# A change to a kernel

A Trainium2 kernel in raw Bass. Each change is traced through the code before it is run; then its result is given, and at the end why.

## The inputs

From the reference program:

~~~python
kernel_name = 'mk_gnn_preln_d2_gnn_r8_6b074a'
~~~

The reference program's inputs, by name, type and shape:

~~~text
x: float32 [1250, 512]
src: int32 [21250]
dst: int32 [21250]
edge_attr_128: float32 [21250, 128]
L0_gnn_Wl0: float32 [512, 512]
L0_gnn_bl0: float32 [512]
L0_gnn_Wr0: float32 [512, 512]
L0_gnn_Wl1: float32 [512, 512]
L0_gnn_bl1: float32 [512]
L0_gnn_Wr1: float32 [512, 512]
L1_gnn_W1: float32 [512, 640]
L1_gnn_b1: float32 [512]
L1_gnn_W2: float32 [512, 512]
L1_gnn_b2: float32 [512]
L1_gnn_W_ih: float32 [1536, 512]
L1_gnn_W_hh: float32 [1536, 512]
L1_gnn_b_ih: float32 [1536]
L1_gnn_b_hh: float32 [1536]
L1_gnn_gamma: float32 [512]
L1_gnn_beta: float32 [512]
L1_gnn_run_mean: float32 [512]
L1_gnn_run_var: float32 [512]
~~~

## The kernel

This version passes the check below. Parts that the changes do not touch are left out, as marked.

~~~python
import concourse.bass as bass
from concourse import mybir
from contextlib import ExitStack
P = 128
N = 1250
D = 512
ED = 128
E = 21250
NT = -(-N // P)
NP = NT * P
LAST = N - (NT - 1) * P
KC = D // P
ET = -(-E // P)
FULL = E // P
TAIL = E - FULL * P
U = 3
TC = 172
ROWS2 = ET - P
# ... lines 19 to 27 stand in the diff
    if _n:
        JOBS.append(("g", _n - 1))
# ... lines 30 to 47 left out
def build_gnn(nc, x, src, dst, edge_attr, Wl0, bl0, Wr0, Wl1, bl1, Wr1, W1, b1, W2, b2, W_ih, W_hh,
              b_ih, b_hh, gamma, beta, run_mean, run_var, out, p_table, h_stash, xh_stash):
    f32, f32r, f16, i32 = mybir.dt.float32, mybir.dt.float32r, mybir.dt.float16, mybir.dt.int32
    ALU, ACT, AX = mybir.AluOpType, mybir.ActivationFunctionType, mybir.AxisListType
    weight_rows = {"Wl0": Wl0, "Wr0": Wr0, "Wl1": Wl1, "Wr1": Wr1, "W1a": W1, "W2": W2}
    for g, gate in enumerate("rzn"):
        weight_rows["ih_" + gate] = W_ih[g * D:(g + 1) * D, :]
        weight_rows["hh_" + gate] = W_hh[g * D:(g + 1) * D, :]
    with ExitStack() as ctx:
        KB = 1024
# ... lines 58 to 63 left out
        class Part:
            def __init__(self, start, nbytes):
                self.at, self.end = start, start + nbytes
            def __call__(self, name, shape, dt):
                size = mybir.dt.size(dt)
                for s in shape[1:]:
                    size *= s
                size += (-size) % 32
                t = nc.alloc_sbuf_tensor_at(name, shape, dt, offset=self.at)
                self.at += size
                assert self.at <= self.end, (name, self.at - self.end)
                return t
        def part(nbytes):
            return Part(region(nbytes), nbytes)
        misc = part(13 * KB + KB // 4)
        ident = misc("ident", [P, P], f32)
        cntb = Part(misc.at, 5 * KB)("cntb", [P, NP], f32)
        iota = misc("iota", [P, NP], f32)
        srcI = misc("srcI", [P, TC], i32)
        dstF = misc("dstF", [P, TC], f32)
        tab = misc("tab", [1, 32], i32)
        ea_row = misc("ea_row", [1, TC], i32)
        cnt = misc("cnt", [P, NT], f32)
        rcnt = misc("rcnt", [P, NT], f32)
        bn6 = misc("bn6", [P, NT, 6], f32)
        mv = misc("mv", [P, NT, 2], f32)
        ln = misc("ln", [P, 6, NT], f32)
        rstd = misc("rstd", [P, NT], f32)
        shift = misc("shift", [P, NT], f32)
        w1b_at = misc.at
        W1b_hi = misc("W1b_hi", [P, D], f32r)
        W1b_lo = misc("W1b_lo", [P, D], f32r)
        W1b_done = Part(w1b_at, 4 * KB)
# ... lines 97 to 106 stand in the diff
        slot["E"] = (W1b_hi, W1b_lo)
# ... lines 108 to 122 stand in the diff
        src_i = rows("src_i", [P, 2, P], i32)
        real_i = rows("real_i", [P, P], i32)
# ... lines 125 to 135 left out
        line = rows("line", [1, 8, 32], f32)
# ... lines 137 to 139 left out
        RT_lo = late("RT_lo", [P, KC, NP], f32r)
        late_at = late.at
# ... lines 142 to 151 stand in the diff
        h2 = before("h2", [P, NT, D], f32)
        gru = Part(late_at, 30 * KB)
        slot["C"] = (gru("slotC_hi", [P, KC, D], f32r), gru("slotC_lo", [P, KC, D], f32r))
        ta = [gru(f"ta{j}", [P, D], f32) for j in range(2)]
        tb = [gru(f"tb{j}", [P, D], f32) for j in range(2)]
        tc = [gru(f"tc{j}", [P, D], f32) for j in range(2)]
# ... lines 158 to 163 stand in the diff
        ht = [tmps(f"ht{j}", [P, D], f32) for j in range(2)]
        va = [tmps(f"va{j}", [P, D], f32) for j in range(2)]
        za = [tmps(f"za{j}", [P, D], f32) for j in range(2)]
# ... lines 167 to 169 left out
        tf = [gates(f"tf{j}", [P, D], f32) for j in range(2)]
        bias = part(10 * KB)
# ... lines 172 to 175 left out
        G_b = bias("G_b", [P, D], f32)
        B_b = bias("B_b", [P, D], f32)
# ... lines 178 to 180 left out
        psA = [ctx.enter_context(nc.psum_tensor(f"psA{q}", [P, 3 * D], f32)) for q in range(2)]
        psT = [ctx.enter_context(nc.psum_tensor(f"psT{q}", [P, D], f32)) for q in range(2)]
        bank = [psA[b // 3][:, (b % 3) * D:(b % 3 + 1) * D] for b in range(6)]
        names = """idx_zero idx_loaded x_loaded const rows_f ends_made tables ends_bcast tile_tables
# ... lines 185 to 195 stand in the diff
        h_loaded = [ctx.enter_context(nc.semaphore(f"s_h_loaded{j}")) for j in range(2)]
        xh_loaded = [ctx.enter_context(nc.semaphore(f"s_xh_loaded{j}")) for j in range(2)]
        out_stored = [ctx.enter_context(nc.semaphore(f"s_out_stored{j}")) for j in range(2)]
        block = ctx.enter_context(nc.Block())
        def chunk_visits(eng, c):
            base = eng.value_load(tab[0:1, c:c + 1], min_val=-U * 700, max_val=ET)
            v0 = eng.value_load(tab[0:1, 16 + c:17 + c], min_val=1, max_val=700)
            v1 = eng.value_load(tab[0:1, 17 + c:18 + c], min_val=2, max_val=700)
            return base, v0, v1
        def first_tile(eng, v, base):
            return nc.s_assert_within(eng.snap(v * U + base), 0, TC - U,
                                      skip_runtime_bounds_check_because="the tile tables bound the visits")
        @block.sync
        def _(sp):
# ... lines 210 to 217 left out
            sp.dma_start(real_i[0:FULL - P, :], dst[P * P:FULL * P].rearrange("(t p) -> t p", p=P))\
              .then_inc(S["idx_loaded"], 16)
            sp.dma_start(real_i[FULL - P:FULL - P + 1, :], dst[E - P:E].unsqueeze(0)).then_inc(S["idx_loaded"], 16)
            def stage_weights(w):
                if STAGED.index(w):
                    sp.wait_ge(S["tr_pe"], LAST_JOB[STAGED[STAGED.index(w) - 1]] + 1)
# ... lines 224 to 230 stand in the diff
            sp.dma_start(b2col[:, :], b2.rearrange("(k p) -> p k", p=P), allow_slow_non_contiguous=True)\
              .then_inc(S["bias_loaded"], 16)
            for w in STAGED[1:5]:
                stage_weights(w)
            stage_weights("W2")
# ... lines 236 to 263 stand in the diff
                sp.sem_inc(S["sp_gate"], 1)
                for j in range(U):
                    sp.dma_start(ea[j][:, :], edge_attr[0:P, :]).then_inc(ea_loaded[j], 16)
# ... lines 267 to 290 left out
        def _(pool):
            chain = [0]
            def link(ins):
                chain[0] += 1
                ins.then_inc(S["pool_chain"], 1)
                pool.wait_ge(S["pool_chain"], chain[0])
# ... lines 297 to 315 left out
            pool.memset(ones16[:, :], 1.0)
            pool.memset(zeros16[:, :], 0.0).then_inc(S["const"], 1)
# ... lines 318 to 345 stand in the diff
            for j in range(U):
                pool.wait_ge(S["q_used"], end * U + (j + 1))
                pool.sem_inc(S["gate"], 1)
# ... lines 349 to 351 left out
            for n in range(NT):
# ... lines 353 to 355 left out
                pool.tensor_tensor(ta[n % 2][:, :], ta[n % 2][:, :], bin_b[:, :], ALU.add).then_inc(S["n_bias"], 1)
            for n in range(NT):
                pool.wait_ge(S["n_made"], n + 1)
                pool.wait_ge(h_loaded[n % 2], 16 * (n // 2 + 1))
                if n >= 2:
# ... lines 361 to 374 stand in the diff
            def hi_part(name, k):
# ... lines 376 to 382 stand in the diff
                    o = W1b_hi[:, :]
# ... lines 384 to 393 stand in the diff
                else:
# ... lines 395 to 417 stand in the diff
                act.wait_ge(S["z_made"], n + 1)
                if n >= 2:
                    act.wait_ge(S["tr_pe"], JOB[("g", n - 2)] + 1)
                act.activation(ht[n % 2][:, :], za[n % 2][:, :], ACT.Relu).then_inc(S["g_made"], 1)
                if n:
                    hi_part("g", n - 1)
            hi_part("g", NT - 1)
            for n in range(NT):
# ... lines 426 to 446 stand in the diff
            def hi_of_edges(v):
                act.wait_ge(S["ea_T"], v + 1)
                act.wait_ge(S["q_done"], U * v)
                act.activation(eaT_hi[:, :, :], bank[5][:, 0:U * P].rearrange("p (j e) -> p j e", j=U),
                               ACT.Copy).then_inc(S["ea_hi"], 1)
# ... lines 452 to 459 stand in the diff
            for c in range(NT):
                base, v0, v1 = chunk_visits(act, c)
                with act.Fori(v0, v1) as v:
                    hi_of_edges(v + 2)
                    relu_messages(v + 1)
                act.wait_ge(S["R_done"], c + 1)
# ... lines 466 to 471 stand in the diff
            for n in range(KC):
                hi_part("hh_r", n)
# ... lines 474 to 498 left out
        def _(dve):
            chain = [0]
            def link(ins):
                chain[0] += 1
                ins.then_inc(S["dve_chain"], 1)
                dve.wait_ge(S["dve_chain"], chain[0])
# ... lines 505 to 532 left out
            dve.tensor_copy(srcI[:, :], psT[0][:, 256:256 + TC])
            dve.tensor_copy(srcF[:, :], psT[0][:, 256:256 + TC]).then_inc(S["tile_tables"], 1)
# ... lines 535 to 540 stand in the diff
            link(dve.tensor_copy(line[0:1, 3, 16:16 + NT], line_i[0:1, 1, 0:NT]))
            for k in range(4):
# ... lines 543 to 549 left out
            def ln_finish(k):
                dve.tensor_scalar(ln[:, 0, :], mv[:, :, 1], EPS, None, ALU.add).then_inc(S["ln_stats"], 1)
                dve.wait_ge(S["ln_sqrt"], k + 1)
                link(dve.reciprocal(ln[:, 2, :], ln[:, 1, :]))
                link(dve.tensor_tensor(ln[:, 3, :], ln[:, 2, :], ln[:, 2, :], ALU.mult))
                link(dve.tensor_tensor(ln[:, 4, :], ln[:, 3, :], ln[:, 0, :], ALU.mult))
                link(dve.tensor_scalar(ln[:, 5, :], ln[:, 4, :], -0.5, 1.5, ALU.mult, ALU.add))
# ... lines 557 to 588 stand in the diff
                    hi, lo = W1b_hi[:, :], W1b_lo[:, :]
# ... lines 590 to 596 stand in the diff
            dve.wait_ge(S["tab_ready"], 1)
            dve.wait_ge(S["tile_tables"], 1)
            for c in range(NT):
                base, v0, v1 = chunk_visits(dve, c)
                with dve.Fori(v0, v1) as v:
# ... lines 602 to 619 stand in the diff
                    dve.wait_ge(S["g_made"], n - 1)
                link(dve.tensor_tensor(va[n % 2][:, :], bank[4 + n % 2], (bl0_b, bl1_b)[layer][:, :], ALU.add))
                dve.scalar_tensor_tensor(za[n % 2][:, :], bank[2 + n % 2], rcnt[:, n:n + 1], va[n % 2][:, :],
                                         ALU.mult, ALU.add).then_inc(S["z_made"], 1)
            for n in range(NT):
# ... lines 625 to 627 left out
                if n:
                    lo_part("g", n - 1)
            lo_part("g", NT - 1)
# ... lines 631 to 645 stand in the diff
                lo_part("W2", k)
            ln_finish(1)
# ... lines 648 to 658 left out
            def lo_of_edges(v):
                dve.wait_ge(S["ea_hi"], v)
                dve.tensor_tensor(eaT_lo[:, :, :], bank[5][:, 0:U * P].rearrange("p (j e) -> p j e", j=U),
                                  eaT_hi[:, :, :].bitcast(f32), ALU.subtract).then_inc(S["ea_lo"], 1)
            def add_gathered(v):
                for j in range(U):
# ... lines 665 to 675 stand in the diff
            for c in range(NT):
                base, v0, v1 = chunk_visits(dve, c)
                with dve.Fori(v0, v1) as v:
                    t = first_tile(dve, v, base)
                    dve.wait_ge(S["summed"], v * U + U)
                    for j in range(U):
                        last = dve.tensor_scalar(hot[j][:, :], iota[:, c * P:(c + 1) * P],
# ... lines 683 to 686 left out
                if c:
                    lo_part("R", c - 1)
            lo_part("R", NT - 1)
# ... lines 690 to 699 stand in the diff
                last = dve.tensor_copy(cntb[:, q * D:q * D + w], bank[q][:, 0:w])
            last.then_inc(S["cntb_out"], 1)
# ... lines 702 to 749 left out
            def z_finish(n):
                dve.wait_ge(S["z_gate"], n + 1)
                dve.wait_ge(S["z_diff"], n + 1)
                dve.tensor_tensor(tb[n % 2][:, :], tb[n % 2][:, :], td[n % 2][:, :], ALU.mult)\
                   .then_inc(S["z_mul"], 1)
# ... lines 755 to 761 stand in the diff
                   .then_inc(S["z_out"], 1)
# ... lines 763 to 771 left out
        def _(pe):
# ... lines 773 to 787 left out
            def job(name, k):
                j = JOB[(name, k)]
                if j >= 2:
                    pe.wait_ge(S["tr_lo"], j - 1)
                if name in STAGED and k == 0:
                    pe.wait_ge(S["staged"], 16 * (STAGED.index(name) + 1))
                for b in range(KC):
                    if name == "h" or name == "g":
                        i = ht[k % 2][:, b * P:(b + 1) * P]
                    elif name == "h2":
                        i = h2[:, k, b * P:(b + 1) * P]
                    elif name == "R":
                        i = Rtmp[k % 2][:, b * P:(b + 1) * P]
                    elif name == "W1b":
                        i = stage[:, b, D:D + ED]
                    else:
                        i = stage[:, b, k * P:(k + 1) * P]
                    last = pe.transpose(psT[j % 2][:, b * P:(b + 1) * P], i, ident[:, :])
                last.then_inc(S["tr_pe"], 1)
            def product(o, lhs, rhs, start=True, stop=True):
                for kc in range(KC):
                    for p, (a, b) in enumerate(((0, 0), (0, 1), (1, 0))):
                        last = pe.matmul(o, lhs[a](kc), rhs[b](kc), start=start and kc == 0 and p == 0,
# ... lines 811 to 817 stand in the diff
            pe.wait_ge(S["tab_ready"], 1)
            pe.wait_ge(S["const"], 2)
# ... lines 820 to 825 stand in the diff
                A = psA[c % 2]
                for q in range(3):
                    pe.matmul(A[:, q * D:(q + 1) * D], zeros16[:, 0:P], zeros16[:, :], start=True, stop=False)
                base, v0, v1 = chunk_visits(pe, c)
# ... lines 830 to 835 stand in the diff
                        pe.matmul(A[:, NP:NP + 1], hot_dst[j][:, :], ones16[:, :], start=False, stop=False)\
                          .then_inc(S["hot_used"], 1)
# ... lines 838 to 867 stand in the diff
                product_sv(0, n)
# ... lines 869 to 905 left out
            def multiply_edges(v):
                pe.wait_ge(S["ea_lo"], v + 1)
                for j in range(U):
                    pe.wait_ge(S["q_used"], v * U + (j + 1))
                    pe.matmul(bank[j], eaT_hi[:, j, :], W1b_hi[:, :], start=True, stop=False)
                    pe.matmul(bank[j], eaT_hi[:, j, :], W1b_lo[:, :], start=False, stop=False)
# ... lines 912 to 918 stand in the diff
            pe.sem_inc(S["q_done"], U)
# ... lines 920 to 926 stand in the diff
            for c in range(NT):
                if c >= 2:
                    pe.wait_ge(S["R_out"], c - 1)
                R = bank[3 + c % 2]
                pe.matmul(R, zeros[:, 0:P], zeros[:, :], start=True, stop=False)
                base, v0, v1 = chunk_visits(pe, c)
                with pe.Fori(v0, v1) as v:
                    multiply_edges(v + 1)
                    transpose_edges(v + 2)
# ... lines 936 to 942 stand in the diff
                    job("R", c - 1)
            pe.wait_ge(S["R_out"], NT)
# ... lines 945 to 951 stand in the diff
            w2 = slot[SLOT["W2"]]
# ... lines 953 to 998 left out
def kernel(**inputs):
# ... lines 1000 to 1005 left out
    for name in _INS:
        a = _np.ascontiguousarray(inputs[name])
        arrays[f"in_{name}"] = a
        args.append(nc.dram_tensor(f"in_{name}", a.shape, _mybir.dt.from_np(a.dtype), kind="ExternalInput").ap())
    f32 = _mybir.dt.float32
    args.append(nc.dram_tensor("out_0", (N, D), f32, kind="ExternalOutput").ap())
    args.append(nc.dram_tensor("p_table", (NP, D), f32, kind="Internal").ap())
    args.append(nc.dram_tensor("h_stash", (P, NT, D), f32, kind="Internal").ap())
    args.append(nc.dram_tensor("xh_stash", (P, NT, D), f32, kind="Internal").ap())
# ... lines 1015 to 1017 left out
~~~

## The check

Each version is built for the chip and then run in the instruction-level simulator with its race detector on. The run must end, and the outputs must be finite and agree with the reference within bounds. A version can fail by a data race, a semaphore race, a deadlock, NaN or inf, wrong values, a read of memory that it has not written, or a refusal by the build. The simulator fills memory that was never written with NaN and refuses most reads of bytes that still belong to an earlier tile. The race detector takes semaphore waits and drains, with what follows from them, as order. Queue order serves between TensorE's matmuls and transposes, except in the row-tile case below; on another engine it does not order a compute instruction's write after an earlier compute instruction's read, whatever the distance. It also counts as data races, when nothing orders them, two engines on one PSUM bank and 32-partition quadrant, reads included; two matmuls from different row tiles of one tiling mode into one bank and quadrant; and two Pool instructions in which different Q7 cores both read or both write the same 16 partitions, the cores being counted from each operand's start partition. A wait on an engine's compute instruction covers its earlier compute instructions. Most reads of SBUF or PSUM bytes last written under another tensor's name are refused, padding included.

## Change 1, to the kernel above

~~~diff
--- before.py
+++ after.py
@@ -19,9 +19,11 @@
 EPS = 1e-5
 JOBS = []
 for _c in range(NT):
-    JOBS.append(("h", _c))
-    if _c < 8:
+    if _c < 2 * KC:
         JOBS.append((("Wl0", "Wr0")[_c // KC], _c % KC))
+    if _c:
+        JOBS.append(("h", _c - 1))
+JOBS.append(("h", NT - 1))
 for _n in range(NT):
     if _n < KC:
         JOBS.append(("Wl1", _n))
@@ -97,10 +99,13 @@
         bin_b = W1b_done("bin_b", [P, D], f32)
         bhn_b = W1b_done("bhn_b", [P, D], f32)
         b2col = misc("b2col", [P, KC], f32)
-        idx = [misc(f"idx{j}", [P, 1], i32) for j in range(U)]
+        idx = misc("idx", [P, U], i32)
+        sums = misc("sums", [P, 3, NT], f32)
         feat = part(40 * KB)
-        hT_hi = feat("hT_hi", [P, KC, NP], f32r)
-        hT_lo = feat("hT_lo", [P, KC, NP], f32r)
+        feat_at = feat.at
+        hT_hi = feat("hT_hi", [P, NT, D], f32r)
+        hT_lo = feat("hT_lo", [P, NT, D], f32r)
+        x1 = Part(feat_at, 20 * KB)("x1", [P, NT, D], f32)
         slots = part(32 * KB)
         slot = {s: (slots(f"slot{s}_hi", [P, KC, D], f32r), slots(f"slot{s}_lo", [P, KC, D], f32r))
                 for s in "AB"}
@@ -108,15 +113,19 @@
         stage = part(10 * KB)("stage", [P, KC, D + ED], f32)
         big = region(70 * KB)
         sage = Part(big, 70 * KB)
+        at_at = sage.at
         AT = sage("AT", [P, NT, NP], f32)
+        AT_r = Part(at_at, 50 * KB)("AT_r", [P, NT, NP], f32r)
         u_at = sage.at
-        u = sage("u", [P, NT, D], f32)
+        u_hi = sage("u_hi", [P, NT, D], f32r)
+        u_all = Part(u_at, 20 * KB)("u_all", [P, NT, D], f32)
         hots = Part(u_at, 20 * KB)
         hot_src = [hots(f"hot_src{j}", [P, NP], f16) for j in range(U)]
         hot_dst = [hots(f"hot_dst{j}", [P, P], f16) for j in range(U)]
         iota16 = hots("iota16", [P, NP], f16)
         srcF = hots("srcF", [P, TC], f32)
         ones16 = hots("ones16", [P, 1], f16)
+        dcol = hots("dcol", [P, U], f32)
         zeros16 = hots("zeros16", [P, D], f16)
         rows = Part(big, 50 * KB)
         dst_i = rows("dst_i", [P, 2, P], i32)
@@ -142,10 +151,12 @@
         edge = Part(late_at, 30 * KB)
         gathered = [edge(f"gathered{j}", [P, D], f32) for j in range(U)]
         msg = [edge(f"msg{j}", [P, D], f32) for j in range(U)]
+        msg_hi = edge("msg_hi", [P, D], f32r)
+        msg_lo = edge("msg_lo", [P, D], f32r)
         ea = [edge(f"ea{j}", [P, ED], f32) for j in range(U)]
         eaT_hi = edge("eaT_hi", [P, U, P], f32r)
         eaT_lo = edge("eaT_lo", [P, U, P], f32r)
-        hot = [edge(f"hot{j}", [P, P], f32) for j in range(U)]
+        hot = [edge(f"hot{j}", [P, P], f32r if j == 0 else f32) for j in range(U)]
         Rtmp = [edge(f"Rtmp{j}", [P, D], f32) for j in range(2)]
         zeros = edge("zeros", [P, D], f16)
         before = Part(big, 20 * KB)
@@ -158,6 +169,7 @@
         xs = part(20 * KB)
         x_at = xs.at
         xt = xs("xt", [P, NT, D], f32)
+        u_lo = Part(x_at, 20 * KB)("u_lo", [P, NT, D], f32r)
         rn = Part(x_at, 20 * KB)("rn", [P, NT, D], f32)
         tmps = part(12 * KB)
         tmp_at = tmps.at
@@ -185,11 +197,13 @@
             reach_made reach_T tab_ready hot_ready hot_used counts_done counts_out counts_in ln_stats ln_sqrt ln_ready
             h_made staged tr_pe tr_hi tr_lo u_done u_out sv_done sv_read z_made g_made x1_made
             h2_made p_done p_made xh_made h_stored xh_stored bias_loaded bias_sqrt bias_made
+            dst_made dcol_made idx_free msg_lo u_lo u_whole sums_made
             ea_T ea_hi ea_lo q_done q_used msg_made hot_made summed gate idx_made
             R_done R_out diag_made cntb_done cntb_out agg_done agg_f agg_hi agg_lo
             r_done r_sum r_made n_done n_hn n_mul n_bias n_sum n_made z_done z_sum z_gate z_diff z_mul
-            z_new z_scaled z_out dve_chain act_chain pool_chain sp_gate gate_bias n_bias_loaded""".split()
+            z_base z_out dve_chain act_chain pool_chain sp_gate gate_bias n_bias_loaded""".split()
         S = {n: ctx.enter_context(nc.semaphore("s_" + n)) for n in names}
+        x_again = [ctx.enter_context(nc.semaphore(f"s_x_again{j}")) for j in range(2)]
         p_stored = [ctx.enter_context(nc.semaphore(f"s_p_stored{j}")) for j in range(2)]
         ea_loaded = [ctx.enter_context(nc.semaphore(f"s_ea_loaded{j}")) for j in range(U)]
         p_gathered = [ctx.enter_context(nc.semaphore(f"s_p_gathered{j}")) for j in range(U)]
@@ -224,7 +238,9 @@
                 rows_of = weight_rows[w]
                 sp.dma_start(stage[:, :, 0:rows_of.shape[1]], rows_of.rearrange("(b p) k -> p b k", p=P))\
                   .then_inc(S["staged"], 16)
+            sp.wait_ge(S["idx_loaded"], 16 * 8)
             stage_weights("Wl0")
+            sp.wait_ge(S["x_loaded"], 32)
             for t, a in ((bl0_b, bl0), (bl1_b, bl1), (b1_b, b1), (G_b, run_var), (B_b, beta),
                          (za[0], gamma), (za[1], run_mean)):
                 sp.dma_start(t[:, :], a.partition_broadcast(P)).then_inc(S["bias_loaded"], 16)
@@ -236,28 +252,28 @@
             for n in range(NT):
                 sp.wait_ge(S["p_made"], n + 1)
                 sp.dma_start(p_table[n * P:(n + 1) * P, :], va[n % 2][:, :]).then_inc(p_stored[n % 2], 16)
+            for j in range(2):
+                sp.wait_ge(p_stored[j], 16 * (NT // 2))
+            stage_weights("ih_r")
             sp.wait_ge(S["h2_made"], NT)
             sp.dma_start(h_stash[:, :, :], h2[:, :, :]).then_inc(S["h_stored"], 16)
             sp.wait_ge(S["xh_made"], NT)
             sp.dma_start(xh_stash[:, :, :], xt[:, :, :]).then_inc(S["xh_stored"], 16)
-            for j in range(2):
-                sp.wait_ge(p_stored[j], 16 * (NT // 2))
             for t, a in ((br_b, b_ih[0:D]), (bz_b, b_ih[D:2 * D]), (va[0], b_hh[0:D]), (va[1], b_hh[D:2 * D])):
                 sp.dma_start(t[:, :], a.partition_broadcast(P)).then_inc(S["gate_bias"], 16)
-            stage_weights("ih_r")
-            stage_weights("hh_r")
             sp.wait_ge(S["tab_ready"], 1)
-            sp.wait_ge(S["h_stored"], 16)
             sp.wait_ge(S["counts_in"], 1)
             for c in range(NT):
                 base, v0, v1 = chunk_visits(sp, c)
                 with sp.Fori(v0, v1) as v:
                     t = first_tile(sp, v, base)
+                    row = [sp.value_load(ea_row[0:1, bass.ds(t + j, 1)], min_val=0, max_val=E - P) for j in range(U)]
                     sp.wait_ge(S["ea_T"], v)
                     sp.sem_inc(S["sp_gate"], 1)
                     for j in range(U):
-                        row = sp.value_load(ea_row[0:1, bass.ds(t + j, 1)], min_val=0, max_val=E - P)
-                        sp.dma_start(ea[j][:, :], edge_attr[bass.ds(row, P), :]).then_inc(ea_loaded[j], 16)
+                        sp.dma_start(ea[j][:, :], edge_attr[bass.ds(row[j], P), :]).then_inc(ea_loaded[j], 16)
+                if c == 0:
+                    stage_weights("hh_r")
             end = sp.value_load(tab[0:1, 16 + NT:17 + NT], min_val=2, max_val=700)
             for k in range(2):
                 sp.wait_ge(S["ea_T"], end + k)
@@ -318,28 +334,45 @@
             link(pool.iota(ea_row[:, :], pattern=[[P, TC]], base=0, channel_multiplier=0))
             link(pool.tensor_scalar(ea_row[:, :], ea_row[:, :], E - P, None, ALU.min))
             pool.memset(tab[0:1, 28:32], 0).then_inc(S["counts_in"], 1)
-            pool.wait_ge(S["bias_made"], 1)
-            for n in range(NT):
-                pool.wait_ge(S["h2_made"], n + 1)
-                link(pool.tensor_tensor(xt[:, n, :], xt[:, n, :], h2[:, n, :], ALU.add))
-                pool.tensor_tensor(xt[:, n, :], xt[:, n, :], B_b[:, :], ALU.add).then_inc(S["xh_made"], 1)
-            pool.wait_ge(p_stored[0], 16 * (NT // 2))
-            pool.wait_ge(p_stored[1], 16 * (NT // 2))
-            pool.wait_ge(S["h_stored"], 16)
-            pool.memset(zeros[:, :], 0.0).then_inc(S["const"], 1)
-            def gather(j):
-                pool.indirect_dma_start(
-                    out=gathered[j][:, :], out_offset=None, in_=p_table[:, :],
-                    in_offset=bass.IndirectOffsetOnAxis(ap=idx[j][:, 0:1], axis=0)).then_inc(p_gathered[j], 16)
+            pool.wait_ge(S["tab_ready"], 1)
+            pool.wait_ge(S["tile_tables"], 1)
             for c in range(NT):
                 base, v0, v1 = chunk_visits(pool, c)
                 with pool.Fori(v0, v1) as v:
                     t = first_tile(pool, v, base)
+                    pool.wait_ge(S["dst_made"], v * U)
+                    pool.sem_inc(S["gate"], 1)
+                    pool.tensor_copy(dcol[:, :], dstF[:, bass.ds(t, U)]).then_inc(S["dcol_made"], 1)
+                    pool.wait_ge(S["dcol_made"], v)
+                    pool.sem_inc(S["gate"], 1)
+                    for j in range(U):
+                        pool.wait_ge(S["hot_used"], v * U + (j + 1))
+                        pool.sem_inc(S["gate"], 1)
+                        pool.tensor_scalar(hot_dst[j][:, :], iota16[:, c * P:(c + 1) * P],
+                                           dcol[:, j:j + 1], None, ALU.is_equal)\
+                            .then_inc(S["dst_made"], 1)
+            for n in range(NT):
+                pool.wait_ge(S["h2_made"], n + 1)
+                pool.tensor_tensor(xt[:, n, :], x1[:, n, :], h2[:, n, :], ALU.add).then_inc(S["xh_made"], 1)
+            pool.memset(zeros[:, :], 0.0).then_inc(S["const"], 1)
+            pool.wait_ge(p_stored[0], 16 * (NT // 2))
+            pool.wait_ge(p_stored[1], 16 * (NT // 2))
+            def gather(j):
+                pool.indirect_dma_start(
+                    out=gathered[j][:, :], out_offset=None, in_=p_table[:, :],
+                    in_offset=bass.IndirectOffsetOnAxis(ap=idx[:, j:j + 1], axis=0),
+                    engine_sem=S["idx_free"]).then_inc(p_gathered[j], 16)
+            for c in range(NT):
+                base, v0, v1 = chunk_visits(pool, c)
+                with pool.Fori(v0, v1) as v:
+                    t = first_tile(pool, v, base)
+                    pool.wait_ge(S["idx_free"], v * U)
+                    pool.sem_inc(S["gate"], 1)
+                    pool.tensor_copy(idx[:, :], srcI[:, bass.ds(t, U)]).then_inc(S["idx_made"], 1)
+                    pool.wait_ge(S["idx_made"], v)
+                    pool.sem_inc(S["gate"], 1)
                     for j in range(U):
                         pool.wait_ge(S["q_used"], v * U + (j + 1))
-                        pool.sem_inc(S["gate"], 1)
-                        pool.tensor_copy(idx[j][:, :], srcI[:, bass.ds(t + j, 1)]).then_inc(S["idx_made"], 1)
-                        pool.wait_ge(S["idx_made"], v * U + (j + 1))
                         pool.sem_inc(S["gate"], 1)
                         gather(j)
             end = pool.value_load(tab[0:1, 16 + NT:17 + NT], min_val=2, max_val=700)
@@ -361,14 +394,15 @@
                     pool.wait_ge(S["z_mul"], n - 1)
                 pool.tensor_tensor(td[n % 2][:, :], te[n % 2][:, :], rn[:, n, :], ALU.subtract)\
                     .then_inc(S["z_diff"], 1)
+                pool.wait_ge(xh_loaded[n % 2], 16 * (n // 2 + 1))
+                pool.tensor_tensor(tf[n % 2][:, :], tf[n % 2][:, :], B_b[:, :], ALU.add).then_inc(S["z_base"], 1)
         @block.scalar
         def _(act):
             act.wait_ge(S["const"], 1)
+            act.wait_ge(S["idx_loaded"], 16 * 8)
             act.dma_start(xt[:, 0:NT - 1, :], x[0:(NT - 1) * P, :].rearrange("(n p) d -> p n d", p=P))\
                .then_inc(S["x_loaded"], 16)
             act.dma_start(xt[0:LAST, NT - 1, :], x[(NT - 1) * P:N, :]).then_inc(S["x_loaded"], 16)
-            act.wait_ge(S["bias_sqrt"], 1)
-            act.activation(G_b[:, :], G_b[:, :], ACT.Sqrt).then_inc(S["bias_sqrt"], 1)
             def ln_root(k):
                 act.wait_ge(S["ln_stats"], k + 1)
                 act.activation(ln[:, 1, :], ln[:, 0, :], ACT.Sqrt).then_inc(S["ln_sqrt"], 1)
@@ -376,7 +410,7 @@
                 j = JOB[(name, k)]
                 act.wait_ge(S["tr_pe"], j + 1)
                 if name in ("h", "g", "h2"):
-                    o = hT_hi[:, :, k * P:(k + 1) * P]
+                    o = hT_hi[:, k, :]
                 elif name == "R":
                     o = RT_hi[:, :, k * P:(k + 1) * P]
                 elif name == "W1b":
@@ -384,10 +418,23 @@
                 else:
                     o = slot[SLOT[name]][0][:, k, :]
                 i = psT[j % 2][:, :]
-                if name in ("h", "g", "h2", "R"):
+                if name == "R":
                     i = i.rearrange("p (k n) -> p k n", k=KC)
                 act.activation(o, i, ACT.Copy).then_inc(S["tr_hi"], 1)
-            ln_root(0)
+            act.wait_ge(S["x_loaded"], 32)
+            for n in range(NT):
+                if n >= 2:
+                    act.wait_ge(S["sums_made"], n - 1)
+                act.activation(va[n % 2][:, :], xt[:, n, :], ACT.Copy, accum_out=sums[:, 0, n:n + 1])\
+                   .then_inc(S["sums_made"], 1)
+            act.wait_ge(S["sums_made"], NT)
+            act.activation(sums[:, 1, :], sums[:, 0, :], ACT.Copy, scale=-1.0 / D).then_inc(S["sums_made"], 1)
+            act.wait_ge(S["sums_made"], NT + 1)
+            for n in range(NT):
+                if n >= 2:
+                    act.wait_ge(S["sums_made"], NT + n)
+                act.activation(va[n % 2][:, :], xt[:, n, :], ACT.Square, bias=sums[:, 1, n:n + 1],
+                               accum_out=sums[:, 2, n:n + 1]).then_inc(S["sums_made"], 1)
             def make_h(c):
                 if c < 2:
                     act.wait_ge(S["ln_ready"], 1)
@@ -395,23 +442,34 @@
                     act.wait_ge(S["tr_pe"], JOB[("h", c - 2)] + 1)
                 act.activation(ht[c % 2][:, :], xt[:, c, :], ACT.Relu, bias=shift[:, c:c + 1],
                                scale=rstd[:, c:c + 1]).then_inc(S["h_made"], 1)
-            make_h(0)
-            make_h(1)
+            act.wait_ge(S["tab_ready"], 1)
+            exact = act.value_load(tab[0:1, 27:28], min_val=0, max_val=1)
             for c in range(NT):
                 act.wait_ge(S["counts_done"], c + 1)
-                act.activation(AT[:, :, c * P:(c + 1) * P],
-                               psA[c % 2][:, 0:NP].rearrange("p (s d) -> p s d", s=NT), ACT.Copy)
+                counts = psA[c % 2][:, 0:NP].rearrange("p (s d) -> p s d", s=NT)
+                with act.If(exact):
+                    act.activation(AT[:, :, c * P:(c + 1) * P], counts, ACT.Copy)
+                with act.Else():
+                    act.activation(AT_r[:, :, c * P:(c + 1) * P], counts, ACT.Copy)
                 act.activation(cnt[:, c:c + 1], psA[c % 2][:, NP:NP + 1], ACT.Copy).then_inc(S["counts_out"], 1)
-                hi_part("h", c)
-                if c < 8:
+                if c < 2 * KC:
                     hi_part(("Wl0", "Wr0")[c // KC], c % KC)
-                if c + 2 < NT:
-                    make_h(c + 2)
+                if c == 0:
+                    ln_root(0)
+                    make_h(0)
+                    make_h(1)
+                else:
+                    hi_part("h", c - 1)
+                    if c + 1 < NT:
+                        make_h(c + 1)
+            hi_part("h", NT - 1)
             def u_out(layer, n):
                 act.wait_ge(S["u_done"], layer * NT + n + 1)
-                act.activation(u[:, n, :], bank[n % 2], ACT.Copy).then_inc(S["u_out"], 1)
+                act.activation(u_hi[:, n, :], bank[n % 2], ACT.Copy).then_inc(S["u_out"], 1)
             for n in range(NT):
                 u_out(0, n)
+            act.wait_ge(S["bias_sqrt"], 1)
+            act.activation(G_b[:, :], G_b[:, :], ACT.Sqrt).then_inc(S["bias_sqrt"], 1)
             for n in range(NT):
                 if n < KC:
                     hi_part("Wl1", n)
@@ -426,21 +484,32 @@
                 if n < KC:
                     hi_part("Wr1", n)
                 u_out(1, n)
-            for n in range(KC):
-                hi_part("W1a", n)
-            hi_part("W1b", 0)
+            def reload_x(n):
+                act.dma_start(ht[n % 2][0:P if n < NT - 1 else LAST, :], x[n * P:min((n + 1) * P, N), :])\
+                   .then_inc(x_again[n % 2], 16)
+            reload_x(0)
+            reload_x(1)
+            for n in range(NT):
+                if n < KC:
+                    hi_part("W1a", n)
+                if n == KC:
+                    hi_part("W1b", 0)
+                if n + 2 < NT:
+                    act.wait_ge(S["x1_made"], n + 1)
+                    reload_x(n + 2)
             for n in range(KC):
                 hi_part("W2", n)
             ln_root(1)
             act.wait_ge(S["ln_ready"], 2)
             def make_h2(n):
-                act.activation(h2[:, n, :], xt[:, n, :], ACT.Relu, bias=shift[:, n:n + 1],
+                act.activation(h2[:, n, :], x1[:, n, :], ACT.Relu, bias=shift[:, n:n + 1],
                                scale=rstd[:, n:n + 1]).then_inc(S["h2_made"], 1)
             make_h2(0)
             make_h2(1)
             for n in range(NT):
                 if n + 2 < NT:
                     make_h2(n + 2)
+                act.wait_ge(S["xh_made"], n + 1)
                 hi_part("h2", n)
             for n in range(KC):
                 hi_part("ih_r", n)
@@ -452,8 +521,8 @@
             def relu_messages(v):
                 for j in range(U):
                     act.wait_ge(S["q_used"], v * U + (U + j + 1))
-                    act.activation(msg[j][:, :], msg[j][:, :], ACT.Relu).then_inc(S["msg_made"], 1)
-            act.wait_ge(S["h_stored"], 16)
+                    act.activation(msg[j][:, :] if j else msg_hi[:, :], msg[j][:, :], ACT.Relu)\
+                       .then_inc(S["msg_made"], 1)
             hi_of_edges(1)
             hi_of_edges(2)
             relu_messages(1)
@@ -466,6 +535,8 @@
                 if c >= 2:
                     act.wait_ge(S["tr_pe"], JOB[("R", c - 2)] + 1)
                 act.activation(Rtmp[c % 2][:, :], bank[3 + c % 2], ACT.Copy).then_inc(S["R_out"], 1)
+                if c == 1:
+                    act.wait_ge(S["h_stored"], 16)
                 if c:
                     hi_part("R", c - 1)
             hi_part("R", NT - 1)
@@ -535,6 +606,8 @@
             dve.wait_ge(S["reach_T"], 1)
             dve.tensor_copy(line[0:1, 0, 0:NT], psT[1][0:1, 0:NT])
             link(dve.tensor_copy(line[0:1, 1, 0:NT], psT[1][0:1, 16:16 + NT]))
+            link(dve.tensor_reduce(line[0:1, 5, 0:1], line[0:1, 2, 0:NT], AX.X, ALU.max))
+            dve.tensor_scalar(tab[0:1, 27:28], line[0:1, 5, 0:1], float(4096 // P), None, ALU.is_gt)
             link(dve.tensor_tensor(line[0:1, 2, 0:NT], line[0:1, 1, 0:NT], line[0:1, 0, 0:NT], ALU.subtract))
             link(dve.tensor_scalar(line_i[0:1, 0, 0:NT], line[0:1, 2, 0:NT], float(U - 1), 43691.0, ALU.add, ALU.mult))
             link(dve.tensor_scalar(line_i[0:1, 1, 0:NT], line_i[0:1, 0, 0:NT], 17, None, ALU.logical_shift_right))
@@ -557,32 +630,11 @@
                 link(dve.tensor_tensor(rstd[:, :], ln[:, 5, :], ln[:, 2, :], ALU.mult))
                 dve.scalar_tensor_tensor(shift[:, :], mv[:, :, 0], -1.0, rstd[:, :], ALU.mult, ALU.mult)\
                    .then_inc(S["ln_ready"], 1)
-            dve.wait_ge(S["bias_loaded"], 16 * 8)
-            link(dve.tensor_scalar(za[1][:, :], za[1][:, :], -1.0, None, ALU.mult))
-            link(dve.tensor_scalar(G_b[:, :], G_b[:, :], EPS, None, ALU.add))
-            dve.tensor_copy(va[0][:, :], G_b[:, :]).then_inc(S["bias_sqrt"], 1)
-            dve.wait_ge(S["x_loaded"], 32)
-            for n in range(NT):
-                last = dve.bn_stats(bn6[:, n, :], xt[:, n, :])
-            link(last)
-            for n in range(NT):
-                last = dve.bn_aggr(mv[:, n, :], bn6[:, n, :])
-            link(last)
-            dve.wait_ge(S["bias_sqrt"], 2)
-            link(dve.reciprocal(va[1][:, :], G_b[:, :]))
-            link(dve.tensor_tensor(G_b[:, :], va[1][:, :], va[1][:, :], ALU.mult))
-            link(dve.tensor_tensor(G_b[:, :], G_b[:, :], va[0][:, :], ALU.mult))
-            link(dve.tensor_scalar(G_b[:, :], G_b[:, :], -0.5, 1.5, ALU.mult, ALU.add))
-            link(dve.tensor_tensor(G_b[:, :], G_b[:, :], va[1][:, :], ALU.mult))
-            link(dve.tensor_tensor(G_b[:, :], G_b[:, :], za[0][:, :], ALU.mult))
-            link(dve.tensor_tensor(za[1][:, :], za[1][:, :], G_b[:, :], ALU.mult))
-            dve.tensor_tensor(B_b[:, :], B_b[:, :], za[1][:, :], ALU.add).then_inc(S["bias_made"], 1)
-            ln_finish(0)
             def lo_part(name, k):
                 j = JOB[(name, k)]
                 dve.wait_ge(S["tr_hi"], j + 1)
                 if name in ("h", "g", "h2"):
-                    hi, lo = (t[:, :, k * P:(k + 1) * P] for t in (hT_hi, hT_lo))
+                    hi, lo = (t[:, k, :] for t in (hT_hi, hT_lo))
                 elif name == "R":
                     hi, lo = (t[:, :, k * P:(k + 1) * P] for t in (RT_hi, RT_lo))
                 elif name == "W1b":
@@ -590,7 +642,7 @@
                 else:
                     hi, lo = (t[:, k, :] for t in slot[SLOT[name]])
                 i = psT[j % 2][:, :]
-                if name in ("h", "g", "h2", "R"):
+                if name == "R":
                     i = i.rearrange("p (k n) -> p k n", k=KC)
                 dve.tensor_tensor(lo, i, hi.bitcast(f32), ALU.subtract).then_inc(S["tr_lo"], 1)
             dve.wait_ge(S["const"], 2)
@@ -602,18 +654,50 @@
                     t = first_tile(dve, v, base)
                     for j in range(U):
                         dve.wait_ge(S["hot_used"], v * U + (j + 1))
-                        dve.tensor_scalar(hot_dst[j][:, :], iota16[:, c * P:(c + 1) * P],
-                                          dstF[:, bass.ds(t + j, 1)], None, ALU.is_equal)
                         dve.tensor_scalar(hot_src[j][:, :], iota16[:, :], srcF[:, bass.ds(t + j, 1)], None,
                                           ALU.is_equal).then_inc(S["hot_ready"], 1)
-                if c:
-                    lo_part("h", c - 1)
-                    if c - 1 < 8:
-                        lo_part(("Wl0", "Wr0")[(c - 1) // KC], (c - 1) % KC)
+                if 0 < c <= 2 * KC:
+                    lo_part(("Wl0", "Wr0")[(c - 1) // KC], (c - 1) % KC)
+                if c == 0:
+                    dve.wait_ge(S["sums_made"], 2 * NT + 1)
+                    dve.tensor_scalar(mv[:, :, 0], sums[:, 1, :], -1.0, None, ALU.mult)
+                    link(dve.tensor_scalar(mv[:, :, 1], sums[:, 2, :], 1.0 / D, None, ALU.mult))
+                    ln_finish(0)
+                if c >= 2:
+                    lo_part("h", c - 2)
+            lo_part("h", NT - 2)
             lo_part("h", NT - 1)
             dve.wait_ge(S["counts_out"], NT)
             link(dve.tensor_scalar(rcnt[:, :], cnt[:, :], 1.0, None, ALU.max))
             link(dve.reciprocal(rcnt[:, :], rcnt[:, :]))
+            def u_whole(layer):
+                dve.wait_ge(S["u_lo"], (layer + 1) * NT)
+                with dve.If(exact):
+                    for n in range(NT):
+                        dve.tensor_tensor(u_all[:, n, :], u_hi[:, n, :].bitcast(f32), u_lo[:, n, :].bitcast(f32),
+                                          ALU.add)
+                dve.drain().then_inc(S["u_whole"], 1)
+            def u_lo_of(layer, n):
+                dve.wait_ge(S["u_out"], layer * NT + n + 1)
+                dve.tensor_tensor(u_lo[:, n, :], bank[n % 2], u_hi[:, n, :].bitcast(f32), ALU.subtract)\
+                   .then_inc(S["u_lo"], 1)
+            exact = dve.value_load(tab[0:1, 27:28], min_val=0, max_val=1)
+            for n in range(NT):
+                u_lo_of(0, n)
+            u_whole(0)
+            dve.wait_ge(S["bias_loaded"], 16 * 8)
+            link(dve.tensor_scalar(G_b[:, :], G_b[:, :], EPS, None, ALU.add))
+            dve.tensor_scalar(za[1][:, :], za[1][:, :], -1.0, None, ALU.mult)
+            dve.tensor_copy(va[0][:, :], G_b[:, :]).then_inc(S["bias_sqrt"], 1)
+            dve.wait_ge(S["bias_sqrt"], 2)
+            link(dve.reciprocal(va[1][:, :], G_b[:, :]))
+            link(dve.tensor_tensor(G_b[:, :], va[1][:, :], va[1][:, :], ALU.mult))
+            link(dve.tensor_tensor(G_b[:, :], G_b[:, :], va[0][:, :], ALU.mult))
+            link(dve.tensor_scalar(G_b[:, :], G_b[:, :], -0.5, 1.5, ALU.mult, ALU.add))
+            link(dve.tensor_tensor(G_b[:, :], G_b[:, :], va[1][:, :], ALU.mult))
+            link(dve.tensor_tensor(G_b[:, :], G_b[:, :], za[0][:, :], ALU.mult))
+            link(dve.tensor_tensor(za[1][:, :], za[1][:, :], G_b[:, :], ALU.mult))
+            link(dve.tensor_tensor(B_b[:, :], B_b[:, :], za[1][:, :], ALU.add))
             def sage_sum(layer, n):
                 dve.wait_ge(S["sv_done"], layer * NT + n + 1)
                 if layer == 0 and n >= 2:
@@ -631,15 +715,20 @@
             for n in range(NT):
                 if n < KC:
                     lo_part("Wr1", n)
+                u_lo_of(1, n)
+            u_whole(1)
             for n in range(NT):
                 sage_sum(1, n)
                 dve.wait_ge(S["z_made"], NT + n + 1)
-                link(dve.scalar_tensor_tensor(xt[:, n, :], za[n % 2][:, :], 0.0, xt[:, n, :], ALU.max, ALU.add))
+                dve.wait_ge(x_again[n % 2], 16 * (n // 2 + 1))
+                dve.scalar_tensor_tensor(x1[:, n, :], za[n % 2][:, :], 0.0, ht[n % 2][:, :], ALU.max, ALU.add)\
+                   .then_inc(S["x1_made"], 1)
+                dve.wait_ge(S["x1_made"], n + 1)
                 if n < KC:
                     lo_part("W1a", n)
                 if n == KC:
                     lo_part("W1b", 0)
-                link(dve.bn_stats(bn6[:, n, :], xt[:, n, :]))
+                link(dve.bn_stats(bn6[:, n, :], x1[:, n, :]))
                 last = dve.bn_aggr(mv[:, n, :], bn6[:, n, :])
             link(last)
             for k in range(KC):
@@ -665,11 +754,15 @@
                     dve.wait_ge(S["q_done"], v * U + (j + 1))
                     dve.wait_ge(S["summed"], v * U + (j + 1))
                     dve.wait_ge(p_gathered[j], v * 16)
+                    if j == 0:
+                        dve.wait_ge(S["msg_lo"], v)
                     dve.tensor_tensor(msg[j][:, :], bank[j], gathered[j][:, :], ALU.add).then_inc(S["q_used"], 1)
+                dve.wait_ge(S["msg_made"], v * U + 1)
+                dve.scalar_tensor_tensor(msg_lo[:, :], msg[0][:, :], 0.0, msg_hi[:, :].bitcast(f32),
+                                         ALU.max, ALU.subtract).then_inc(S["msg_lo"], 1)
             dve.wait_ge(S["gate_bias"], 64)
             dve.tensor_tensor(br_b[:, :], br_b[:, :], va[0][:, :], ALU.add)
             link(dve.tensor_tensor(bz_b[:, :], bz_b[:, :], va[1][:, :], ALU.add))
-            dve.wait_ge(S["h_stored"], 16)
             lo_of_edges(1)
             lo_of_edges(2)
             add_gathered(1)
@@ -690,10 +783,10 @@
             for c in range(NT):
                 if c >= 2:
                     dve.wait_ge(S["cntb_done"], c - 1)
-                dve.tensor_scalar(hot[c % 2][:, :], ident[:, :], cnt[:, c:c + 1], None, ALU.mult)\
+                dve.tensor_scalar(hot[1 + c % 2][:, :], ident[:, :], cnt[:, c:c + 1], None, ALU.mult)\
                    .then_inc(S["diag_made"], 1)
                 if c == 0:
-                    dve.memset(hot[2][:, :], 1.0).then_inc(S["diag_made"], 1)
+                    dve.memset(Rtmp[0][:, 0:P], 1.0).then_inc(S["diag_made"], 1)
             for q in range(3):
                 w = min(D, NP - q * D)
                 dve.wait_ge(S["cntb_done"], min(NT, KC * (q + 1)))
@@ -755,7 +848,7 @@
                 dve.wait_ge(S["z_mul"], n + 1)
                 link(dve.tensor_tensor(tb[n % 2][:, :], tb[n % 2][:, :], rn[:, n, :], ALU.add))
                 link(dve.tensor_tensor(tb[n % 2][:, :], tb[n % 2][:, :], G_b[:, :], ALU.mult))
-                dve.wait_ge(xh_loaded[n % 2], 16 * (n // 2 + 1))
+                dve.wait_ge(S["z_base"], n + 1)
                 if n >= 2:
                     dve.wait_ge(out_stored[n % 2], 16 * (n // 2))
                 dve.tensor_tensor(tc[n % 2][:, :], tb[n % 2][:, :], tf[n % 2][:, :], ALU.add)\
@@ -811,7 +904,9 @@
                                          stop=stop and kc == KC - 1 and p == 2)
                 return last
             def nodes(t, n):
-                return tuple((lambda kc, y=y: y[:, kc, n * P:(n + 1) * P]) for y in t)
+                if t is RT:
+                    return tuple((lambda kc, y=y: y[:, kc, n * P:(n + 1) * P]) for y in t)
+                return tuple((lambda kc, y=y: y[:, n, kc * P:(kc + 1) * P]) for y in t)
             def weights(name):
                 return tuple((lambda kc, y=y: y[:, kc, :]) for y in slot[SLOT[name]])
             hT, RT = (hT_hi, hT_lo), (RT_hi, RT_lo)
@@ -820,6 +915,7 @@
             pe.wait_ge(S["tile_tables"], 1)
             pe.sem_inc(S["hot_used"], 2 * U)
             pe.sem_inc(S["hot_ready"], U)
+            pe.sem_inc(S["dst_made"], U)
             for c in range(NT):
                 if c >= 2:
                     pe.wait_ge(S["counts_out"], c - 1)
@@ -830,6 +926,7 @@
                 with pe.Fori(v0, v1) as v:
                     for j in range(U):
                         pe.wait_ge(S["hot_ready"], v * U + (j + 1))
+                        pe.wait_ge(S["dst_made"], v * U + (j + 1))
                         for s in range(NT):
                             pe.matmul(A[:, s * P:(s + 1) * P], hot_src[j][:, s * P:(s + 1) * P], hot_dst[j][:, :],
                                       start=False, stop=False)
@@ -838,30 +935,40 @@
                 for q in range(3):
                     last = pe.matmul(A[:, q * D:(q + 1) * D], zeros16[:, 0:P], zeros16[:, :], start=False, stop=True)
                 last.then_inc(S["counts_done"], 1)
-                pe.wait_ge(S["h_made"], c + 1)
-                job("h", c)
-                if c < 8:
+                if c < 2 * KC:
                     job(("Wl0", "Wr0")[c // KC], c % KC)
+                if c:
+                    pe.wait_ge(S["h_made"], c)
+                    job("h", c - 1)
+            pe.wait_ge(S["h_made"], NT)
+            job("h", NT - 1)
             def product_u(layer, n):
                 i = layer * NT + n
                 if i >= 2:
-                    pe.wait_ge(S["u_out"], i - 1)
+                    pe.wait_ge(S["u_lo"], i - 1)
                 if n < 1 or layer == 0:
                     pe.wait_ge(S["tr_lo"], JOB[(("h", "g")[layer], NT - 1)] + 1)
                 product(bank[n % 2], nodes(hT, n), weights(f"Wl{layer}")).then_inc(S["u_done"], 1)
             def product_sv(layer, n):
                 i = layer * NT + n
                 if n == 0:
-                    pe.wait_ge(S["u_out"], (layer + 1) * NT)
+                    pe.wait_ge(S["u_whole"], layer + 1)
                     pe.wait_ge(S["tr_lo"], LAST_JOB[f"Wr{layer}"] + 1)
                 if i >= 2:
                     pe.wait_ge(S["z_made"], i - 1)
-                for s in range(NT):
-                    pe.matmul(bank[2 + n % 2], AT[:, s, n * P:(n + 1) * P], u[:, s, :], start=s == 0, stop=s == NT - 1)
+                o = bank[2 + n % 2]
+                with pe.If(exact):
+                    for s in range(NT):
+                        pe.matmul(o, AT[:, s, n * P:(n + 1) * P], u_all[:, s, :], start=s == 0, stop=s == NT - 1)
+                with pe.Else():
+                    for s in range(NT):
+                        pe.matmul(o, AT_r[:, s, n * P:(n + 1) * P], u_hi[:, s, :], start=s == 0, stop=False)
+                        pe.matmul(o, AT_r[:, s, n * P:(n + 1) * P], u_lo[:, s, :], start=False, stop=s == NT - 1)
                 product(bank[4 + n % 2], nodes(hT, n), weights(f"Wr{layer}")).then_inc(S["sv_done"], 1)
             pe.wait_ge(S["counts_out"], NT)
             for n in range(NT):
                 product_u(0, n)
+            exact = pe.value_load(tab[0:1, 27:28], min_val=0, max_val=1)
             for n in range(NT):
                 if n < KC:
                     job("Wl1", n)
@@ -912,7 +1019,6 @@
                     pe.matmul(bank[j], eaT_lo[:, j, :], W1b_hi[:, :], start=False, stop=True)\
                       .then_inc(S["q_done"], 1)
             pe.wait_ge(S["p_made"], NT)
-            pe.wait_ge(S["h_stored"], 16)
             pe.wait_ge(S["const"], 3)
             pe.sem_inc(S["ea_T"], 1)
             pe.sem_inc(S["ea_lo"], 1)
@@ -920,7 +1026,8 @@
             pe.sem_inc(S["q_used"], 2 * U)
             pe.sem_inc(S["summed"], 2 * U)
             pe.sem_inc(S["msg_made"], U)
-            pe.sem_inc(S["idx_made"], U)
+            pe.sem_inc(S["idx_free"], U)
+            pe.sem_inc(S["msg_lo"], 1)
             transpose_edges(1)
             multiply_edges(1)
             transpose_edges(2)
@@ -936,7 +1043,13 @@
                     pe.wait_ge(S["hot_made"], v)
                     for j in range(U):
                         pe.wait_ge(S["msg_made"], v * U + (j + 1))
-                        pe.matmul(R, hot[j][:, :], msg[j][:, :], start=False, stop=False).then_inc(S["summed"], 1)
+                        if j == 0:
+                            pe.wait_ge(S["msg_lo"], v + 1)
+                            pe.matmul(R, hot[0][:, :], msg_hi[:, :], start=False, stop=False)
+                            last = pe.matmul(R, hot[0][:, :], msg_lo[:, :], start=False, stop=False)
+                        else:
+                            last = pe.matmul(R, hot[j][:, :], msg[j][:, :], start=False, stop=False)
+                        last.then_inc(S["summed"], 1)
                 pe.matmul(R, zeros[:, 0:P], zeros[:, :], start=False, stop=True).then_inc(S["R_done"], 1)
                 if c:
                     pe.wait_ge(S["R_out"], c)
@@ -945,7 +1058,7 @@
             job("R", NT - 1)
             for c in range(NT):
                 pe.wait_ge(S["diag_made"], c + 2)
-                pe.matmul(bank[c // KC][:, (c % KC) * P:(c % KC + 1) * P], hot[2][:, :], hot[c % 2][:, :],
+                pe.matmul(bank[c // KC][:, (c % KC) * P:(c % KC + 1) * P], Rtmp[0][:, 0:P], hot[1 + c % 2][:, :],
                           start=True, stop=True).then_inc(S["cntb_done"], 1)
             for k in range(KC):
                 job("hh_r", k)
~~~

### Trace

1. The diff, in order.
 - JOBS: the weight job comes first in each chunk and `h` lags by one.
 - Buffers: `idx` becomes [P,3]; `sums`, `dcol`, `msg_hi`, `msg_lo` are added. `hT` becomes [P,NT,D]. `x1` aliases `hT_hi`, `AT_r` aliases `AT`, `u_all` aliases `u_hi`, `u_lo` aliases `xt`. `hot[0]` becomes f32r.
 - Semaphores: `dst_made`, `dcol_made`, `idx_free`, `msg_lo`, `u_lo`, `u_whole`, `sums_made`, `z_base`, `x_again`.
 - SP: staging moves, row loads are hoisted, `h_stored` waits go.
 - Pool: makes `hot_dst`; `xh` becomes x1+h2; gathers use `idx[:, j]`; `B_b` is added late.
 - ACT: LN sums, If/Else on `exact`, reload of x.
 - DVE: writes `tab[27]`, makes `u_lo`, `u_whole`, `x1`, `msg_lo`; the bias fold moves.
 - PE: new `nodes`, If/Else products, split message matmul.

2. JOBS against three engines. The list is Wl0_0, Wl0_1, h0, Wl0_2, h1, and so on. PE at c=0 issues Wl0_0; at c=1, Wl0_1 then h0 (j=2, needing `tr_lo`≥1). DVE at c=1 does lo of Wl0_0; at c=2, Wl0_1 then h0; at c=8, Wr0_3 then h6; at c=9, h7; afterwards h8 and h9. ACT at c=1 does hi of Wl0_1, then h0. At c=2 PE's j=3 needs `tr_lo`≥2, which DVE reaches inside its own c=2, after building hots. No cycle appears, and the orders agree.

3. Does ln_root at c=0 stall? ACT waits `ln_stats`; DVE at c=0 waits `sums_made` ≥ 21. ACT makes 10+1+10 = 21 before its chunk loop. That closes it.

4. `hot_dst` on Pool. PE seeds `dst_made` with 3 and `hot_used` with 6. At v=1 Pool needs `dst_made`≥3 and makes `dcol_made` 1, then needs `hot_used`≥4,5,6, all met, and raises `dst_made` to 6. PE's wait at v=1 is 4, 5, 6. At v=2 Pool needs 6, so `dcol` is not overwritten before its readers end. At v=2 `hot_used`≥7 would be the first increment of visit 1, though hot_dst[0] is exactly what that matmul read; the condition is right. Pool touches only SBUF here.

5. DVE table hunk. The lines run: `tensor_copy(line[0:1, 0, 0:NT], psT[1]...)`, `tensor_copy(line[0:1, 1, 0:NT], ...)`, then the new `link(dve.tensor_reduce(line[0:1, 5, 0:1], line[0:1, 2, 0:NT], AX.X, ALU.max))`, then `tab[0:1, 27:28]` from `line[0:1, 5, 0:1]`, and only then `tensor_tensor(line[0:1, 2, 0:NT], line[0:1, 1...], line[0:1, 0...], ALU.subtract)`. Who writes row 2 before the reduce? Rows 0 and 1 are written just above, 10 words each at row pitch 32 words; neither write reaches row 2, at words 64 to 73. The subtraction that defines row 2 as the tile span per chunk stands two instructions later. `line` is a fresh piece of `rows` in `big`; its other aliases there (`AT`, `AT_r`, `h2`, `RT_hi`) are written later, since counting waits for `tab_ready`. Lines 505 to 532 are left out, so an earlier clear of `line` is not excluded, but no printed line writes row 2 first. DVE runs this before any loop, on every schedule, so the reduce reads 10 never-written words.

6. What would follow if the read were let through? The words are NaN, `line` row 5 is the maximum of NaN, and `is_gt` 32 would most likely give 0 in the integer `tab`. `exact` then takes the Else branch, and with few edges per pair the counts are small. So the outputs could even be right; the failure is the read itself. The neighbours are ordered: the reduce is linked before the flag and the subtract.

7. Is column 27 safe otherwise? Chunk tables use 0..9 and 16..26, and Pool's memset covers 28..31. The later `link`s cover the unlinked flag write, so `exact` loads after `tab_ready` see it.

8. `x1` over `hT_hi`. Both are NT·D·4 = 20480 bytes per partition, and node n now lies in row n. `x1[:, n]` is written after `sv_done` NT+n+1, when product_sv(1,n) has finished with row n, and later products read only later rows. For h2, `hi_part("h2", n)` overwrites row n after `act.wait_ge(S["xh_made"], n + 1)`; the bn reads are before `ln_ready`. This holds.

9. `u_lo` over `xt`. The last `xt` read is make_h(9); its transposition and the `hT` chain precede `u_done`, hence `u_lo_of`. Pool rewrites `xt` after `h2_made`, which follows every layer 1 product. Residual x comes back into `ht` by reload; reload_x(n+2) waits `x1_made` n+1, and x1 waits `x_again[n%2]` ≥ 16·(n//2+1). The last tile loads 98 rows; rows 98 to 127 keep finite older `ht` values of the same tensor.

10. PSUM: u_lo_of reads `bank[n % 2]` after `u_out`, so ACT and DVE are in turn, and product_u waits on `u_lo` i−1. Clean.

11. Messages. `msg_lo` is seeded with 1: add_gathered(1) needs 1, then makes 2, and PE at v=1 needs 2. relu writes `msg_hi` after `q_used`, whose j=0 increment follows summed and the msg_lo of the earlier visit, so reuse is ordered. `idx`: the seed of `idx_free` is 3 and v=1 needs 3; whether `engine_sem` adds one per gather is not printed. `hot[0]` is left out of the diagonal step, and the `Rtmp[0]` memset follows the R transposes.

12. Weighing. Steps 2 to 4 and 7 to 11 give no certain fault. Step 5 is certain on every schedule and comes earliest: row 2 of `line` is reduced before the subtraction that writes it. The forecast is a refused read of unwritten memory. The remaining doubt is a hidden clear of `line`, or the fault being reported as NaN.

Verdict before the run: it reads memory that it has not written, or goes out of bounds (chance of passing: 7 in 100).

### Result

The version failed with a data race.

~~~text
RaceCondition: Single-core race (core 0)
WRITE(idx_68) without proper synchronization with prior op READ(idx_68) that updates s_p_gathered0 to 16, but this WRITE only waited on s_p_gathered0 >= 0.
Prior Instruction I-2023 :  PL DMACopy out=[dt.float32@gathered0_111_set:[[512, 128], [1, 512]]] in=[dt.float32@p_table_set:[[512, 1280], [1, 512]], dt.int32@idx_68_set:[[3, 128], [1, 1]], R[Pool_last_index_2021]] queue=qPoolDynamic mode=Copy oob_is_err=True cce_op=AluOpType.bypass single_packet=False ant_dge_precooked=False  update:S[s_p_gathered0]+=16 update:S[s_idx_free]++1
Current Instruction I-2008 :  PL TensorCopy out=[dt.int32@idx_68_set:[[3, 128], [1, 3]]] in=[dt.int32@srcI_52_set:R[Pool_tmp_2013][[172, 128], [1, 3]]]  update:S[s_idx_made]++1
~~~

## Trying a fix

The message pairs I-2023, the gather of slot 0, which reads column 0 of `idx`, with I-2008, the Pool `tensor_copy` that rewrites all three columns. The gather raises `p_gathered0` to 16 and `idx_free` by 1; the copy counts as having waited only for `p_gathered0` >= 0. In visit 2 it waits for `idx_free` >= 6, seed 3 plus three `engine_sem` increments, and those evidently do not mark the end of the DMA's index read. The change's `pool.wait_ge(S["idx_free"], v * U)` set this off, before any `q_used` wait. A repair must order the copy after all three earlier gathers complete. `q_used` >= v * U + U does so: its seed is 6, and each of the three later adds waits for its own `p_gathered[j]`. `dcol` has no such gap, since only compute instructions read it.

~~~diff
--- before.py
+++ after.py
@@ -361,11 +361,10 @@
                 pool.indirect_dma_start(
                     out=gathered[j][:, :], out_offset=None, in_=p_table[:, :],
-                    in_offset=bass.IndirectOffsetOnAxis(ap=idx[:, j:j + 1], axis=0),
-                    engine_sem=S["idx_free"]).then_inc(p_gathered[j], 16)
+                    in_offset=bass.IndirectOffsetOnAxis(ap=idx[:, j:j + 1], axis=0)).then_inc(p_gathered[j], 16)
             for c in range(NT):
                 base, v0, v1 = chunk_visits(pool, c)
                 with pool.Fori(v0, v1) as v:
                     t = first_tile(pool, v, base)
-                    pool.wait_ge(S["idx_free"], v * U)
+                    pool.wait_ge(S["q_used"], v * U + U)
                     pool.sem_inc(S["gate"], 1)
                     pool.tensor_copy(idx[:, :], srcI[:, bass.ds(t, U)]).then_inc(S["idx_made"], 1)
@@ -1027,5 +1026,4 @@
             pe.sem_inc(S["summed"], 2 * U)
             pe.sem_inc(S["msg_made"], U)
-            pe.sem_inc(S["idx_free"], U)
             pe.sem_inc(S["msg_lo"], 1)
             transpose_edges(1)
~~~

Visit 1 needs `q_used` 6, the seed. Visit 2 needs 9, the three adds of visit 1, each behind its gather's 16, so every index read has ended before the copy. The next increment, 10, waits for a gather issued after this wait, so neither a semaphore race nor a cycle appears. The batched copy stays. The main risk is a second fault in the later edge, diagonal or gate stages, which the stopped run did not reach. Chance of passing: 72 in 100.

The patched version passed the check.

The run confirms that the reported race is gone and that nothing later in the kernel fails the check; the patched version was not run on a chip. The patch cures the fault but adds more order than the index needs: the copy into `idx` and gathers 0 and 1 now wait for all three adds, where three `p_gathered[j]` waits before the copy would do for the index. It gives up `idx_free` and the overlap of the copy and those gathers with the adds, and makes the inner `q_used` waits redundant. No run tested the two hunks singly.

## Why change 1 failed

The rule is that an index tile stays in use until the gather that reads it has completed, so its rewrite must follow that completion count, directly or through another engine. It comes from the message. In the older kernel the copy of `idx[j]` stood behind its own `q_used` wait, and that add had waited for the gather.

Chip: unclear, not run. The Trainium skill's DMA page names the completion semaphore as the order an author has, and has Q7 cores build the descriptors; no printed line shows when `engine_sem` fires.

The trace in hindsight. Step 11 failed: "the seed of `idx_free` is 3 and v=1 needs 3; whether `engine_sem` adds one per gather is not printed". It counted the first trip and stopped, and left open what that increment orders. The second trip is the first in which the copy overwrites a column that a gather reads. Step 12 therefore cleared step 11 wrongly when it found no certain fault in "7 to 11".

Step 5 concluded that the reduce reads never-written words of `line` row 2, and step 12 called this "certain on every schedule", although step 5 itself left an earlier write open. The run reached the Pool gathers without refusing that read, and the patched version keeps the same lines and passes; step 6's NaN falls with it. The counts in steps 2, 4, 7 and 8 recount correctly.

To carry over. When a change lets an index buffer be rewritten on a semaphore other than the gather's completion semaphore, run the second trip and look for a wait, direct or through another engine, that reaches that completion count before the overwrite.
